# A change to a kernel

A Trainium2 kernel in raw Bass. Each change is traced through the code before it is run; then its result is given, and at the end why.

## The kernel

This version passes the check below. Parts that the changes do not touch are left out, as marked.

~~~python
from contextlib import ExitStack
import numpy as np
import concourse.bass as bass
from concourse import mybir
F32 = mybir.dt.float32
F32R = mybir.dt.float32r
BF16 = mybir.dt.bfloat16
ALU = mybir.AluOpType
ACT = mybir.ActivationFunctionType
AX_X = mybir.AxisListType.X
P = 128
T = 512
NT = T // P
BATCHES = 4
PAIRS = BATCHES // 2
LEAVES, LEAF_W, TREES = 16, 64, 3
M1 = LEAVES * LEAF_W // P
STEPS = TREES * M1
EXPERTS, MLPS = 8, 9
MSTEPS = MLPS * 2
HEADS, DH, SLOTS = 16, 8, 6
NSTATE, NHALF = 16, 2
# ... lines 23 to 25 left out
LAYERS = ["ffn", "mha", "ffn", "moe", "mamba", "moe"]
UNITS = [(kind, batch) for kind in LAYERS for batch in range(2)]
COUNT = {kind: sum(1 for u in UNITS if u[0] == kind) for kind in LAYERS}
COUNT["unit"], COUNT["pair"] = len(UNITS), 1
PART_RUNS = [(0, 3, 0), (3, 2, 1), (5, 1, 2)]
QUADS = HEADS // 4
SLOTS_4 = [(0, 0, 4)] + [(qt, h, n) for qt, n in ((1, 2), (2, 1), (3, 1)) for h in range(0, 4, n)]
# ... lines 33 to 35 left out
def heads_plan():
    early, rate = NS1 + 9, 1.6
    jobs = [("slot", n) for n in range(QUADS * NS1)]
    for quad in range(QUADS):
        jobs.insert((quad + 1) * NS1 + quad + 2, ("turn", quad))
    plan = {-1: jobs[:early]}
    for step in range(NS2):
        at = [int(early + rate * (step + n)) for n in range(2)]
        plan[step] = jobs[at[0]:at[1]]
        if step % STEPS_4 == 5 and step > STEPS_4:
            plan[step].append(("rows", step // STEPS_4 - 1))
    plan[NS2] = [("rows", QUADS - 1)]
    return plan
# ... lines 49 to 66 stand in the diff
MAX_ROW = SLOTS * DH
class Signal:
    def __init__(self, sem, kind, per, step=1):
        self.sem, self.kind, self.per, self.step = sem, kind, per, step
        self.made = 0
    def by(self, instruction):
# ... lines 73 to 79 stand in the diff
def program(nc, A, out):
    with ExitStack() as ctx:
        def sb(name, shape, dt=F32, stack=ctx):
            return stack.enter_context(nc.sbuf_tensor(name, shape, dt))
        def sem(name):
            return ctx.enter_context(nc.semaphore(name))
        bank = ctx.enter_context(nc.psum_tensor("bank", [P, 8, T], F32))
# ... lines 87 to 95 left out
        owT = sb("owT", [P, P])
        out_b = sb("out_b", [P, P])
        half = sb("half", [P, NT, EXPERTS])
        euler = sb("euler", [P, NT, EXPERTS])
# ... lines 100 to 105 stand in the diff
        conv_b, b_dt, d_skip = col[:, 13:15], col[:, 15:17], col[:, 17:19]
        amat = sb("amat", [P, NHALF, NSTATE])
        gate_b = sb("gate_b", [P, EXPERTS])
        tri = sb("tri", [P, EXPERTS, EXPERTS])
        ident = sb("ident", [P, P])
# ... lines 111 to 114 left out
        X = sb("X", [P, 2, NT, P])
# ... lines 116 to 129 left out
        cparts = sb("cparts", [P, NT, 96], BF16)
# ... lines 131 to 135 left out
        stage_m8 = sb("stage_m8", [P, 6 * P], F32, s)
# ... lines 137 to 156 left out
        f_vT = sb("f_vT", [P, T], F32, s)
# ... lines 158 to 160 left out
        f_s = sb("f_s", [P, 5, NT], F32, s)
# ... lines 162 to 174 left out
        rope = sb("rope", [P, 2, T], F32, s)
# ... lines 176 to 187 left out
        n_xp = sb("n_xp", [P, NHALF, T + 4], F32, s)
        n_xc = sb("n_xc", [P, NHALF, T], F32, s)
# ... lines 190 to 202 left out
        n_cv = n_cor = n_hc
        n_abs, n_u, n_ln, n_low, n_pos = n_db, n_h, n_da, n_cs, n_dtx
        stack_dram = nc.dram_tensor("stack_dram", [2, 2, P // 2, HEADS // 2, T], BF16, kind="Internal").ap()
        max_dram = nc.dram_tensor("max_dram", [QUADS, 12, T], BF16, kind="Internal").ap()
        signals = []
        def sig(name, kind, per, step=1):
# ... lines 209 to 214 stand in the diff
        pair_done = sem("pair_done")
        low_done = sem("low_done")
        bias_act = sem("bias_act")
        bias_dve = sem("bias_dve")
        amat_done = sem("amat_done")
        unit_done = sem("unit_done")
# ... lines 221 to 231 left out
        t_sc = sig("t_sc", "ffn", 1)
        t_bit = sig("t_bit", "ffn", 1)
        t_cnt = sig("t_cnt", "ffn", TREES)
        t_sel = sig("t_sel", "ffn", TREES)
# ... lines 236 to 241 left out
        f_s1 = sig("f_s1", "ffn", STEPS)
        f_hi = sig("f_hi", "ffn", STEPS)
        f_lo = sig("f_lo", "ffn", STEPS)
        f_s2 = sig("f_s2", "ffn", STEPS)
        f_evh = sig("f_evh", "ffn", TREES)
        f_evl = sig("f_evl", "ffn", 2)
        f_vtr = sig("f_vtr", "ffn", 1)
        f_vok = sig("f_vok", "ffn", 1)
        f_sco = sig("f_sco", "ffn", NT)
        f_max = sig("f_max", "ffn", NT)
        f_prob = sig("f_prob", "ffn", NT)
        f_ptr = sig("f_ptr", "ffn", NT)
# ... lines 254 to 266 left out
        a_proj = sig("a_proj", "mha", 4)
        a_took = sig("a_took", "mha", 4)
        a_vpr = sig("a_vpr", "mha", 1)
        a_rotd = sig("a_rotd", "mha", 2)
        a_prt = sig("a_prt", "mha", 6)
        a_res = sig("a_res", "mha", 4)
        a_fill = sig("a_fill", "mha", 3)
        a_vok = sig("a_vok", "mha", 1)
        a_wr = sig("a_wr", "mha", 12, 16)
        a_ldq = [sig(f"a_ldq_{n}", "mha", 1, 16) for n in range(2)]
        a_ldk = [sig(f"a_ldk_{n}", "mha", 2, 16) for n in range(2)]
        a_rld = sig("a_rld", "pair", 1, 16)
        a_s1 = sig("a_s1", "mha", QUADS * NS1)
        a_m1 = sig("a_m1", "mha", QUADS * NS1)
        a_mpt = sig("a_mpt", "mha", QUADS)
        a_mtr = sig("a_mtr", "mha", QUADS)
        a_mok = sig("a_mok", "mha", QUADS)
        a_mwr = sig("a_mwr", "mha", QUADS, 16)
        a_mld = [sig(f"a_mld_{n}", "mha", 2, 16) for n in range(QUADS)]
        a_s2 = sig("a_s2", "mha", NS2)
        a_e2 = sig("a_e2", "mha", NS2)
        a_pv = sig("a_pv", "mha", 4 * NT)
        a_osb = sig("a_osb", "mha", 4)
        a_otr = sig("a_otr", "mha", 4)
        a_norm = sig("a_norm", "mha", 4)
        a_ctr = sig("a_ctr", "mha", 1)
        a_cok = sig("a_cok", "mha", 1)
        a_out = sig("a_out", "mha", 1)
# ... lines 295 to 301 stand in the diff
        n_bc1 = sig("n_bc1", "mamba", 1)
        n_bcp = sig("n_bcp", "mamba", 1)
        n_mids = sig("n_mids", "mamba", 1)
# ... lines 305 to 320 left out
        n_hcs = sig("n_hcs", "mamba", 2 * NSTATE)
        n_ya = sig("n_ya", "mamba", 2 * NSTATE)
        n_y = sig("n_y", "mamba", 2)
# ... lines 324 to 333 stand in the diff
            return (4, 5, 2, 3)[i % 4] if i < len(HEADS_PLAN[-1]) - 8 else 4 + i % 2
        def flat(ap):
            return ap.rearrange("p a b -> p (a b)")
        numbers = [x.num for x in (unit_done, x_in, x_out, dve_step)] + [x.sem.num for x in signals]
        assert numbers == list(range(unit_done.num, unit_done.num + len(numbers)))
        block = ctx.enter_context(nc.Block())
        NSMALL = 17
        @block.sync
        def _(sp):
            def load(dst, name, signal, part=slice(None)):
                sp.dma_start(dst, A[name][:, part] if name == "mw" else A[name]).then_inc(arrived[signal], 16)
            load(splits[0][2], "fw1", "fw1_in")
            load(stage_b[:], "bias", "bias_in")
            load(splits[1][2], "fw2", "fw2_in")
            small = [(stage_aw, "aw"), (stage_win, "win"), (stage_rw, "rw")] + \
                    [(t[:], name) for t, name in ((owT, "owT"), (wx, "wx"), (wdt, "wdt"), (wout, "wout"), (col, "col"),
                                                  (amat, "a_log"), (gate_b, "gate_b"), (tri, "tri"), (ident, "ident"),
                                                  (out_b, "out_b"), (cbf, "cbf"), (tree, "tree"), (pick, "pick"))]
            assert len(small) + 1 == NSMALL
            for dst, name in small:
                load(dst, name, "small_in")
            load(stage_m8[:], "mw", "small_in", slice(2 * HALF_MW, None))
            sp.wait_ge(low_done, 1)
            load(stage_ma, "mw", "mwa_in", slice(0, HALF_MW))
            sp.wait_ge(low_done, 2)
            load(stage_mb, "mw", "mwb_in", slice(HALF_MW, 2 * HALF_MW))
            for side, name in enumerate(("q_rows", "k_rows")):
                for odd in range(2):
                    sp.dma_start(stack_dram[side, odd, MAX_ROW:], A[name][:, odd]).then_inc(rows_in, 16)
            sp.wait_ge(rows_in, 64)
            with sp.Fori(0, PAIRS) as j:
                for p in range(2):
                    sp.dma_start(X[:, p], A["x"][bass.ds(j * 2 + p, 1)].rearrange("o t p d -> p (o t) d")) \
                        .then_inc(x_in, 16)
# ... lines 368 to 374 stand in the diff
                            if n == 1:
                                sp.wait_ge(a_ldk[0].sem, a_ldk[0].at(k, 1))
                            a_ldq[n].by(sp.dma_start(a_q[:, pairs], stack_dram[0].rearrange("o r h t -> (o r) h t")[:, pairs]))
                        for quad in range(QUADS):
                            sp.wait_ge(a_mok.sem, a_mok.at(k, quad))
                            a_mwr.by(sp.dma_start(max_dram[quad], a_mT))
                            sp.wait_ge(a_mwr.sem, a_mwr.at(k, quad))
                            for odd in range(2):
                                r = 64 * odd + MAX_ROW
                                a_mld[quad].by(sp.dma_start(a_q[r:r + 3, 2 * quad:2 * quad + 2],
                                                      max_dram[quad].rearrange("(c h o) t -> o c h t", c=3, o=2)[odd]))
# ... lines 386 to 392 stand in the diff
                            for slot, n, part in PART_RUNS:
                                for odd in range(2):
                                    src = a_parts[64 * odd:64 * odd + 64]
# ... lines 396 to 402 stand in the diff
                sp.sem_clear(range(numbers[0], numbers[-1] + 1))
                sp.sem_inc(pair_done, 1)
        @block.gpsimd
# ... lines 406 to 412 stand in the diff
                    return
                kind, p = UNITS[u]
                k = kth[u]
# ... lines 416 to 421 left out
                if stage in EXPS and kind == "moe" and UNITS[u - 1][0] == "moe":
# ... lines 423 to 425 left out
            def hand_over(u, i):
                if u + 1 < NU:
                    prologue(u + 1, stage_at(POOL_STAGES, i, UNITS[u + 1][0]))
            with pool.Fori(0, PAIRS) as j:
                prologue(0, "guess")
                for u, (kind, p) in enumerate(UNITS):
                    k = kth[u]
                    if kind == "ffn":
                        prologue(u + 1, "guess")
                    if kind == "moe":
                        for i in range(MSTEPS):
# ... lines 437 to 439 left out
                            hand_over(u, i)
                    if kind == "mha":
# ... lines 442 to 447 left out
                    if kind == "mamba":
                        n_fill.by(nc.gpsimd.memset(n_xp[:, :, 0:3], 0.0))
# ... lines 450 to 468 left out
        def _(act):
            def arrival(signal):
                act.wait_ge(arrived[signal], 16 * (NSMALL if signal == "small_in" else 1))
            def bias_part(first, src):
                bias_rows = biasw[first:P]
                nc.scalar.activation(bias_rows, src[first:P], ACT.Copy).then_inc(bias_act, 1)
# ... lines 475 to 492 left out
            act.drain().then_inc(setup_done, 1)
            act.wait_ge(setup_done, 3)
            def prologue(j, u, stage):
                if u == NU:
                    return
                kind, p = UNITS[u]
                k = kth[u]
                if stage == "high":
# ... lines 501 to 503 left out
                if stage == "exp 0" and kind == "moe" and UNITS[u - 1][0] != "moe":
# ... lines 505 to 507 left out
                if stage in HEAD_PARTS and kind == "mha":
                    side, c = divmod(HEAD_PARTS.index(stage), 3)
                    if c == 0:
                        act.wait_ge(a_rotd.sem, a_rotd.at(k, side))
                    else:
                        act.wait_ge(a_res.sem, a_res.at(k, 2 * side + c - 1))
                    if side == 1 and c == 0:
# ... lines 515 to 527 stand in the diff
                        f_evh.by(act.activation((f_q, f_k)[t][0][:], bank[:, 3 + t, :], ACT.Copy))
                    if i in (21, 23):
                        probs(j, k, (i - 21) // 2)
                    if i == 23:
# ... lines 532 to 537 stand in the diff
                probs(j, k, 3)
                copy_pT(j, k, 3)
            def probs(j, k, qt):
                act.wait_ge(f_max.sem, f_max.at(k, qt))
                if qt >= 2:
                    act.wait_ge(f_ptr.sem, f_ptr.at(k, qt - 2))
                f_prob.by(act.activation(f_p[:, qt % 2, :], bank[:, 5, :], ACT.Exp, bias=f_s[:, 1, qt:qt + 1],
                                         scale=LEAF_SCALE, accum_out=f_s[:, 2, qt:qt + 1]))
            def copy_pT(j, k, qt):
                act.wait_ge(f_ptr.sem, f_ptr.at(k, qt))
                f_pok.by(act.activation(f_pT[:, :, qt * P:(qt + 1) * P],
                                        bank[:, 6, :].rearrange("p (t q) -> p t q", t=NT), ACT.Copy))
            def moe(j, u, k):
                for i in range(MSTEPS + 1):
                    if i < MSTEPS:
# ... lines 553 to 555 left out
                        m_silu.by(act.activation(m_sl[:, i % 2, :], bank[:, i % 2, :], ACT.Silu))
# ... lines 557 to 561 left out
                    hand_over(j, u, i)
                act.wait_ge(m_s2.sem, m_s2.at(k, MSTEPS - 1))
                m_y.by(act.activation(m_yT[:], bank[:, 6, :], ACT.Copy))
            def mha(j, u, k):
# ... lines 566 to 570 left out
                hand_over(j, u, 5)
                max_rows(k, 0)
                for s_ in range(NS2):
# ... lines 574 to 582 left out
                    for job, n in HEADS_PLAN[s_]:
                        if job == "turn":
                            max_rows(k, n)
                    if s_ > HEAD_LAG + 5:
                        hand_over(j, u, s_ - HEAD_LAG)
# ... lines 588 to 590 left out
            def max_rows(k, quad):
# ... lines 592 to 594 left out
                b = job_bank(HEADS_JOBS.index(("turn", quad)))
# ... lines 596 to 601 left out
            def mamba(j, u, k):
                for m in range(2):
                    act.wait_ge(n_in.sem, n_in.at(k, m))
                    n_xps.by(act.activation(n_xp[:, m, 3:3 + T], bank[:, m, :], ACT.Copy))
                for m in range(2):
# ... lines 607 to 614 stand in the diff
                n_bc1.by(act.activation(n_bc[64:96], bank[64:96, 4, :], ACT.Copy))
                for m in range(2):
                    act.wait_ge(n_dtp.sem, n_dtp.at(k, m))
                    n_abss.by(act.activation(n_abs[:, m, :], bank[:, m, :], ACT.Abs, bias=b_dt[:, m:m + 1]))
# ... lines 619 to 621 left out
                n_lns.by(act.activation(n_ln[:], n_u[:], ACT.Ln, bias=1.0))
                act.wait_ge(n_dts.sem, n_dts.at(k, 0))
                for n in range(NSTATE):
# ... lines 625 to 632 left out
                    hand_over(j, u, n)
            def hand_over(j, u, i):
                if u + 1 < NU:
                    prologue(j, u + 1, stage_at(ACT_STAGES, i, UNITS[u + 1][0]))
            with act.Fori(0, PAIRS) as j:
                for stage in ACT_STAGES.values():
                    prologue(j, 0, stage)
                for u, (kind, p) in enumerate(UNITS):
                    {"ffn": ffn, "moe": moe, "mha": mha, "mamba": mamba}[kind](j, u, kth[u])
                    unit_end(act, j, u)
        @block.vector
        def _(dve):
# ... lines 645 to 658 left out
            V.memset(ve, 1.0).then_inc(setup_done, 1)
            dve.wait_ge(setup_done, 3)
            steps = [0]
            def step(j, ins):
                steps[0] += 1
                ins.then_inc(dve_step, 1)
                dve.wait_ge(dve_step, steps[0])
# ... lines 666 to 670 left out
            def stats(j, src):
                for t in range(NT):
                    ins = V.bn_stats(st[:, t, :], src[:, t, :])
                step(j, ins)
                for t in range(NT):
                    ins = V.bn_aggr(mv[:, t, :], st[:, t, :])
                step(j, ins)
            def prologue(j, u, stage):
# ... lines 679 to 687 left out
                if stage == "rows":
# ... lines 689 to 691 left out
                    for t in range(NT):
                        ins = V.tensor_scalar(xn[:, p, t, :], X[:, p, t, :], mv[:, t, 0:1], rstd[:, t:t + 1],
# ... lines 694 to 702 left out
                if stage == "rms" and kind == "mamba":
# ... lines 704 to 706 left out
                    for t in range(NT):
                        ins = V.tensor_scalar(xm[p][:, t, :], xn[:, p, t, :], rstd[:, t:t + 1], None, ALU.mult)
# ... lines 709 to 711 left out
                    g_xl.by(V.scalar_tensor_tensor(xT[1][:, p, :], bank[:, 7, :], norm_w if kind == "mamba" else 1.0,
                                                   xT[0][:, p, :].bitcast(F32), ALU.mult, ALU.subtract))
# ... lines 714 to 726 left out
                if kind == "moe":
# ... lines 728 to 735 left out
                    if stage == "fourth":
                        ranks(j, cmp[p])
                    if stage == "combine":
                        combine(j)
                    if stage == "row":
# ... lines 741 to 744 left out
            def scores(j):
                step(j, V.tensor_reduce(gsum, gexp, AX_X, ALU.add))
                step(j, V.reciprocal(grec, gsum))
                step(j, V.tensor_tensor(gsc, gexp, per_token(grec), ALU.mult))
                step(j, V.tensor_tensor(gbi, gsc, gate_b[:].unsqueeze(1).to_broadcast([P, NT, EXPERTS]), ALU.add))
            def ranks(j, cmp):
                full = [P, NT, EXPERTS, EXPERTS]
                other = gbi.unsqueeze(2).to_broadcast(full)
                own = gbi.unsqueeze(3).to_broadcast(full)
                V.tensor_tensor(cmp[:, 0], other, own, ALU.is_gt)
                step(j, V.tensor_tensor(cmp[:, 1], other, own, ALU.is_equal))
                step(j, V.tensor_tensor(cmp[:, 1], cmp[:, 1], tri[:].unsqueeze(1).to_broadcast(full), ALU.mult))
                step(j, V.tensor_tensor(cmp[:, 0], cmp[:, 0], cmp[:, 1], ALU.add))
                step(j, V.tensor_reduce(grank, cmp[:, 0], AX_X, ALU.add))
            def combine(j):
                step(j, V.scalar_tensor_tensor(gcmb, grank, 1.5, gsc, ALU.is_lt, ALU.mult))
                step(j, V.tensor_copy(cparts[:, :, 0:8], gcmb))
                step(j, V.tensor_tensor(gr1, gcmb, cparts[:, :, 0:8], ALU.subtract))
                step(j, V.tensor_copy(cparts[:, :, 32:40], gr1))
                step(j, V.tensor_tensor(gr2, gr1, cparts[:, :, 32:40], ALU.subtract))
                e_prt.by(V.tensor_copy(cparts[:, :, 64:72], gr2))
            def add_rows(j, p, src, scale=1.0):
                V.scalar_tensor_tensor(flat(X[:, p]), src, scale, flat(X[:, p]), ALU.mult, ALU.add)
            def ffn(j, u, k, p):
                for i in range(STEPS):
# ... lines 770 to 776 stand in the diff
                        f_evl.by(V.tensor_tensor((f_q, f_k)[t][1][:], bank[:, 3 + t, :], (f_q, f_k)[t][0][:].bitcast(F32),
# ... lines 778 to 794 stand in the diff
                f_max.by(V.tensor_scalar(f_s[:, 1, qt:qt + 1], f_s[:, 0, qt:qt + 1], -LEAF_SCALE, None, ALU.mult))
            def moe(j, u, k, p):
                for i in range(MSTEPS):
# ... lines 798 to 802 left out
                    if e < EXPERTS:
                        m_ts.by(V.tensor_tensor(m_t[:, i % 2, :], m_sl[:, i % 2, :], bank[:, 2 + i % 2, :], ALU.mult))
                        dve.wait_ge(m_ts.sem, m_ts.at(k, i))
                        dve.wait_ge(m_cr.sem, m_cr.at(k, e))
                        m_hs.by(V.tensor_tensor(m_h[:, i % 3, :], m_t[:, i % 2, :], bank[:, 4 + e % 2, :], ALU.mult))
                    else:
                        m_hs.by(V.tensor_tensor(m_h[:, i % 3, :], m_sl[:, i % 2, :], bank[:, 2 + i % 2, :], ALU.mult))
                    hand_over(j, u, i)
                dve.wait_ge(m_ytr.sem, m_ytr.at(k, 0))
                add_rows(j, p, bank[:, 0, :], 0.5)
            def mha(j, u, k, p):
                V.tensor_tensor(X[:, p], X[:, p], out_b[:].unsqueeze(1).to_broadcast([P, NT, P]), ALU.add)
                hand_over(j, u, 0)
                hand_over(j, u, 2)
                dve.wait_ge(a_vpr.sem, a_vpr.at(k, 0))
                a_vok.by(V.tensor_copy(a_v[:, :, :, 0:DH], bank[:, 4, :].rearrange("p (t h d) -> p t h d", t=NT, d=DH)))
                for n, (job, which) in enumerate(HEADS_PLAN[-1]):
                    head_job(j, k, job, which)
                    if n == 4:
                        hand_over(j, u, 6)
                for s_ in range(NS2):
                    for job, which in HEADS_PLAN[s_]:
                        head_job(j, k, job, which)
                    if s_ >= HEAD_LAG + 7:
                        hand_over(j, u, s_ - HEAD_LAG)
# ... lines 828 to 830 left out
            def normalise(j, k, g):
# ... lines 832 to 834 left out
                src = bank[:, job_bank(HEADS_JOBS.index(("rows", g))), :].rearrange("p (t c w) -> p t c w", t=NT, c=4)
                step(j, V.reciprocal(a_rec[:], src[:, :, :, DH]))
                a_norm.by(V.tensor_tensor(a_rows[:, :, 32 * g:32 * g + 32].rearrange("p t (c d) -> p t c d", d=DH),
                                          src[:, :, :, 0:DH], a_rec[:].unsqueeze(3).to_broadcast([P, NT, 4, DH]),
                                          ALU.mult))
            def rotate(j, k, p, side, c):
# ... lines 841 to 845 left out
                a_took.by(V.scalar_tensor_tensor((full, other)[c], bank[:, 7, :], HEAD_SCALE if side == 0 else 1.0,
                                                 rope[:, c, :], ALU.mult, ALU.mult))
                if c == 1:
                    dve.wait_ge(a_took.sem, a_took.at(k, 2 * side + 1))
                    a_rotd.by(V.tensor_tensor(full, full, other, ALU.add))
# ... lines 851 to 853 left out
            def head_job(j, k, job, n):
                if job == "rows":
                    normalise(j, k, n)
                if job == "slot":
                    quad, (qt, h0, nh) = n // NS1, SLOTS_4[n % NS1]
                    w = (qt + 1) * P
                    dve.wait_ge(a_s1.sem, a_s1.at(k, n))
                    src = bank[:, job_bank(HEADS_JOBS.index((job, n))), 0:nh * w].rearrange("p (h w) -> p h w", w=w)
                    a_m1.by(V.tensor_reduce(a_mx[:, quad, qt, h0:h0 + nh], src, AX_X, ALU.max, negate=True))
# ... lines 863 to 868 left out
                step(j, V.tensor_copy(a_mp[:, quad, :, 1, :], a_mr[:]))
                step(j, V.tensor_tensor(a_mx[:, quad], a_mr[:], a_mp[:, quad, :, 1, :], ALU.subtract))
                a_mpt.by(V.tensor_copy(a_mp[:, quad, :, 2, :], a_mx[:, quad]))
# ... lines 872 to 887 stand in the diff
                dve.wait_ge(n_mids.sem, n_mids.at(k, 0))
                step(j, V.tensor_tensor(n_r[64:96], n_r[64:96], n_mid[64:96], ALU.subtract))
                n_bcp.by(V.tensor_copy(n_bc[0:32], n_r[64:96]))
                for m in range(2):
                    dve.wait_ge(n_abss.sem, n_abss.at(k, m))
                    ins = V.tensor_scalar(n_pos[:, m, :], bank[:, m, :], b_dt[:, m:m + 1], 0.0, ALU.add, ALU.max)
                n_poss.by(ins)
                dve.wait_ge(n_us.sem, n_us.at(k, 0))
                dve.wait_ge(n_sil.sem, n_sil.at(k, 3))
                step(j, V.tensor_scalar(n_cor[:], n_u[:], 1.0, -1.0, ALU.add, ALU.add))
                step(j, V.tensor_tensor(n_cor[:], n_u[:], n_cor[:], ALU.subtract))
                dve.wait_ge(n_lns.sem, n_lns.at(k, 0))
                step(j, V.tensor_tensor(n_cor[:], n_cor[:], n_ln[:], ALU.add))
# ... lines 901 to 904 left out
                n_dts.by(V.tensor_tensor(n_dt[:], n_cor[:], n_pos[:], ALU.add))
                dve.wait_ge(n_dts.sem, n_dts.at(k, 0))
                dve.wait_ge(n_sil.sem, n_sil.at(k, 3))
                n_dtxs.by(V.tensor_tensor(n_dtx[:], n_dt[:], n_xc[:], ALU.mult))
                dve.wait_ge(n_dtxs.sem, n_dtxs.at(k, 0))
                for n in range(NSTATE):
                    dve.wait_ge(n_br.sem, n_br.at(k, n))
                    for m in range(NHALF):
# ... lines 913 to 915 left out
                        n_dbs.by(V.tensor_tensor(n_db[:, m, :], n_dtx[:, m, :], bank[:, 4 + n % 2, :], ALU.mult))
                    for m in range(NHALF):
# ... lines 918 to 922 left out
                        n_scan.by(V.tensor_tensor_scan(n_h[:, m, :], n_da[:, m, :], n_db[:, m, :], 0.0,
                                                       ALU.mult, ALU.add))
                    hand_over(j, u, n)
# ... lines 926 to 935 left out
            def hand_over(j, u, i):
                if u + 1 < NU:
                    prologue(j, u + 1, stage_at(DVE_STAGES, i, UNITS[u + 1][0]))
# ... lines 939 to 946 left out
        def _(pe):
            mm = nc.tensor.matmul
            pe.wait_ge(setup_done, 3)
# ... lines 950 to 955 left out
            def rows(dst, src, idn):
                for t in range(NT):
                    ins = nc.tensor.transpose(dst(t), src(t), idn)
                return ins
            def back(b, src):
                return rows(lambda t: bank[:, b, t * P:(t + 1) * P], lambda t: src[:, t * P:(t + 1) * P], ident[:])
            def prologue(j, u, stage):
# ... lines 963 to 970 left out
                if kind == "ffn":
                    if stage == "first":
                        pe.wait_ge(g_xl.sem, g_xl.at(u, 0))
                        t_sc.by(product(bank[0:96, 7, :], [rw[0][:, 0:96], rw[1][:, 0:96]], xs(p)))
                    if stage == "second":
                        pe.wait_ge(t_bit.sem, t_bit.at(k, 0))
                        t_cnt.by(mm(bank[:, 7, :], tree[:, 0, :], dbit[:], start=True, stop=True))
                    if stage in ("third", "fourth"):
                        t = ("third", "fourth").index(stage) + 1
                        pe.wait_ge(t_sel.sem, t_sel.at(k, t - 1))
                        t_cnt.by(mm(bank[:, 7, :], tree[:, t, :], dbit[:], start=True, stop=True))
                if kind == "mha" and stage in HEAD_ROTATIONS:
# ... lines 983 to 988 left out
                if kind == "moe":
                    if stage == "first":
                        pe.wait_ge(g_xl.sem, g_xl.at(u, 0))
                        for t in range(NT):
                            x = [xT[c][:, p, t * P:(t + 1) * P] for c in range(2)]
                            ins = product(bank[:, 7, t * EXPERTS:(t + 1) * EXPERTS], x,
                                          [rw[0][:, 96:104], rw[1][:, 96:104]])
                        e_log.by(ins)
                    if stage == "weights":
                        pe.wait_ge(e_prt.sem, e_prt.at(k, 0))
                        tr = bank[0:96, 7, 0:T // 2].bitcast(BF16)
                        e_tr.by(rows(lambda t: tr[:, t * P:(t + 1) * P], lambda t: cparts[:, t, :], identb))
            def ready(j, u):
                kind, p = UNITS[u]
                pe.wait_ge(g_xl.sem, g_xl.at(u, 0))
            def ffn(j, u, k, p):
                x = xs(p)
                ready(j, u)
                pe.wait_ge(t_sel.sem, t_sel.at(k, TREES - 1))
                for i in range(STEPS + 2):
# ... lines 1009 to 1015 stand in the diff
                    if i >= 2:
                        i2 = i - 2
                        t, m = divmod(i2, M1)
                        acc = bank[:, 3 + t % 2, :]
# ... lines 1020 to 1046 stand in the diff
                else:
                    pe.wait_ge(f_prob.sem, f_prob.at(k, qt - 1))
                f_sco.by(product(bank[:, 5, :], [f_q[c][:, qt * P:(qt + 1) * P] for c in range(2)],
                                 [f_k[c][:] for c in range(2)]))
            def turn(j, k, qt):
                pe.wait_ge(f_prob.sem, f_prob.at(k, qt))
                if qt:
                    pe.wait_ge(f_pok.sem, f_pok.at(k, qt - 1))
                f_ptr.by(rows(lambda t: bank[:, 6, t * P:(t + 1) * P],
# ... lines 1056 to 1061 stand in the diff
                f_pv.by(ins)
            def moe(j, u, k, p):
                x = xs(p)
                ready(j, u)
                pe.wait_ge(e_row.sem, e_row.at(k, 0))
                for i in range(MSTEPS + 3):
                    if i < MSTEPS:
# ... lines 1069 to 1073 left out
                        if m == 0 and e < EXPERTS:
                            if e >= 2:
                                pe.wait_ge(m_hs.sem, m_hs.at(k, i - 3))
                            m_cr.by(mm(bank[:, 4 + e % 2, :], pick[:, e:e + 1].to_broadcast([96, P]), R[0:96, p, 0, :],
                                       start=True, stop=True))
                    if i >= 3:
                        i2 = i - 3
                        e, m = divmod(i2, 2)
                        pe.wait_ge(m_lo.sem, m_lo.at(k, i2))
                        m_s2.by(product(bank[:, 6, :], [mw[c][:, e, 4 + m, :] for c in range(2)],
                                        [m_hh[c][:, i2 % 3, :] for c in range(2)], start=i2 == 0, stop=i2 == MSTEPS - 1))
                    hand_over(j, u, i)
# ... lines 1086 to 1088 left out
                m_ytr.by(back(0, m_yT))
            def mha(j, u, k, p):
                x = xs(p)
                ready(j, u)
                for t in range(NT):
                    ins = product(bank[:, 4, t * P:(t + 1) * P], [xT[c][:, p, t * P:(t + 1) * P] for c in range(2)],
                                  [aw[c][:, 4, :] for c in range(2)])
                a_vpr.by(ins)
                hand_over(j, u, 4)
# ... lines 1098 to 1102 left out
                for s_ in range(NS2 + 3):
                    if s_ < NS2:
# ... lines 1105 to 1110 left out
                        for n in range(2):
# ... lines 1112 to 1115 left out
                            ins = mm(bank[:, b, 0:P], identb, mask_kq, start=False, stop=True)
# ... lines 1117 to 1119 left out
                    if s_ >= 3 and s_ % 2 == 1:
# ... lines 1121 to 1125 left out
                        for c in range(4):
                            ring = (2 * q_ + c // 2) % 4
                            ins = mm(bank[32 * c:32 * c + 32, 6, kt * P:T], a_v[:, kt, 4 * g + c, :],
# ... lines 1129 to 1136 left out
                for t in range(NT):
                    ins = mm(bank[:, 2, t * P:(t + 1) * P], a_o[:, t * P:(t + 1) * P], owT[:], start=True, stop=True)
                a_out.by(ins)
# ... lines 1140 to 1142 left out
            def bank_free(k, i):
                if i < len(HEADS_PLAN[-1]) - 8:
                    i -= 2
                if i >= 2:
                    job, n = HEADS_JOBS[i - 2]
                    signal = {"slot": a_m1, "turn": a_mok, "rows": a_norm}[job]
                    pe.wait_ge(signal.sem, signal.at(k, n))
            def head_job(k, job, n):
# ... lines 1151 to 1153 left out
                if job == "slot":
                    quad, (qt, h0, nh) = n // NS1, SLOTS_4[n % NS1]
                    if quad == 2 and n % NS1 == 0:
                        rows_of_half(k, 1)
                    w = (qt + 1) * P
                    for c in range(nh):
                        h = 4 * quad + h0 + c
                        mm(bank[:, b, c * w:(c + 1) * w], a_q[:, h // 2, qt * P:(qt + 1) * P], a_k[:, h, 0:w],
                           start=True, stop=False)
                        ins = mm(bank[:, b, c * w + qt * P:(c + 1) * w], identb, mask_qk, start=False, stop=True)
                    a_s1.by(ins)
                if job == "turn":
                    pe.wait_ge(a_mpt.sem, a_mpt.at(k, n))
                    tr = bank[0:12, b, 0:T // 2].bitcast(BF16)
                    a_mtr.by(rows(lambda t: tr[:, t * P:(t + 1) * P], lambda t: flat(a_mp[:, n, t]), identb))
                if job == "rows":
                    pe.wait_ge(a_osb.sem, a_osb.at(k, n))
                    a_otr.by(back(b, a_o))
            def mamba(j, u, k, p):
                x = xs(p)
# ... lines 1174 to 1179 stand in the diff
                n_xdb.by(ins)
                pe.wait_ge(n_dtc.sem, n_dtc.at(k, 0))
                for m in range(2):
                    n_dtp.by(mm(bank[:, m, :], wdt[:, m, :], n_dtr[:], start=True, stop=True))
# ... lines 1184 to 1187 left out
                for n in range(NSTATE + 2):
                    if n < NSTATE:
                        if n >= 2:
                            pe.wait_ge(n_dbs.sem, n_dbs.at(k, 2 * n - 3))
                        n_br.by(mm(bank[:, 4 + n % 2, :], pick[:, n:n + 1].to_broadcast([96, P]), n_bc[:],
# ... lines 1193 to 1195 left out
                        n_cr.by(mm(bank[:, n % 2, :], pick[:, 16 + n:17 + n].to_broadcast([96, P]), n_bc[:],
                                   start=True, stop=True))
                    if n >= 2:
                        for m in range(2):
# ... lines 1200 to 1210 stand in the diff
                    prologue(j, u + 1, stage_at(PE_STAGES, i, UNITS[u + 1][0]))
            with pe.Fori(0, PAIRS) as j:
                for stage in PE_STAGES.values():
                    prologue(j, 0, stage)
                for u, (kind, p) in enumerate(UNITS):
                    {"ffn": ffn, "moe": moe, "mha": mha, "mamba": mamba}[kind](j, u, kth[u], p)
# ... lines 1217 to 1225 left out
    rope = np.stack([np.concatenate([cos, cos]), np.concatenate([-sin, sin])], 1)
# ... lines 1227 to 1278 left out
def layouts(a):
# ... lines 1280 to 1287 left out
    fw1, fw2, bias = zeros(P, TREES, M1 * P), zeros(P, TREES, M1, P), const["bias"]
# ... lines 1289 to 1319 left out
    for at, name in ((13, "conv_b"), (15, "b_dt"), (17, "D")):
        col[:, at:at + 2] = a[f"L1_attn_{name}"].reshape(NHALF, P).T
    d["gate_b"] = np.broadcast_to(a["L1_ffn_gate_bias"], (P, EXPERTS))
    d.update(fw1=fw1.reshape(P, -1), fw2=fw2.reshape(P, -1), bias=bias, rw=rw, col=col, mw=mw.reshape(P, -1))
# ... lines 1324 to 1340 left out
~~~

## The check

Each version is built for the chip and then run in the instruction-level simulator with its race detector on. The run must end, and the outputs must be finite and agree with the reference within bounds. A version can fail by a data race, a semaphore race, a deadlock, NaN or inf, wrong values, a read of memory that it has not written, or a refusal by the build. The simulator fills memory that was never written with NaN and refuses most reads of bytes that still belong to an earlier tile.

## Change 1, to the kernel above

~~~diff
--- before.py
+++ after.py
@@ -49,18 +49,28 @@
 HEADS_PLAN = heads_plan()
 HEADS_JOBS = [job for step in sorted(HEADS_PLAN) for job in HEADS_PLAN[step]]
 DVE_STAGES = {0: "stats", 2: "rows", 4: "rms", 6: "low", 8: "first", 10: "second", 12: "third", 13: "scores",
-              14: "fourth", 15: "combine", 16: "k first", 17: "row", 18: "k second", 20: "k rest", 22: "k last"}
+              14: "fourth", 15: "combine", 17: "row"}
 POOL_STAGES = {0: "guess", 3: "rms", 8: "exp 0", 9: "exp 1", 10: "exp 2", 11: "exp 3"}
-ACT_STAGES = {5: "high", 8: "exp 0", 11: "q 0", 13: "q 1", 15: "q 2", 19: "k 0", 21: "k 1", 23: "k 2"}
-PE_STAGES = {4: "turn", 7: "first", 9: "second", 11: "third", 13: "fourth", 15: "k first", 16: "k second",
-             17: "weights"}
+ACT_STAGES = {5: "high", 8: "exp 0"}
+PE_STAGES = {4: "turn", 7: "first", 9: "second", 11: "third", 13: "fourth", 16: "weights"}
+HEAD_DVE_STAGES = {0: "stats", 2: "rows", 6: "low", 7: "first", 9: "second", 10: "third", 11: "fourth", 12: "k first",
+                   14: "k second", 15: "k rest", 16: "k last"}
+HEAD_ACT_STAGES = {5: "high", 10: "q 0", 11: "q 1", 12: "q 2", 15: "k 0", 16: "k 1", 17: "k 2"}
+HEAD_PE_STAGES = {4: "turn", 7: "first", 9: "second", 12: "k first", 14: "k second"}
+FFN_LAG = 7
+ATTEND_AT = {0: [("values", 0)], 1: [("score", 2), ("turn", 1)], 3: [("turn", 2), ("score", 3)],
+             5: [("weigh", 0), ("weigh", 1), ("weigh", 2), ("turn", 3)], 7: [("weigh", 3)]}
 EXPS = [f"exp {t}" for t in range(NT)]
 HEAD_PARTS = [f"{side} {c}" for side in "qk" for c in range(3)]
 HEAD_ROTATIONS = ["first", "second", "k first", "k second"]
 HEAD_RESIDUALS = ["third", "fourth", "k rest", "k last"]
-HEAD_LAG = 8
+HEAD_LAG = 12
 def stage_at(table, i, kind):
     late = ("turn", "high", "low")
+    if kind == "mha" and table is not POOL_STAGES:
+        for own, ahead in ((DVE_STAGES, HEAD_DVE_STAGES), (ACT_STAGES, HEAD_ACT_STAGES), (PE_STAGES, HEAD_PE_STAGES)):
+            if table is own:
+                return ahead.get(i)
     if kind == "mamba":
         table = {n + 2 * (name in late): name for n, name in table.items() if name in late + ("stats", "rows", "rms", "guess")}
     return table.get(i)
@@ -73,7 +83,7 @@
         self.made += 1
         instruction.then_inc(self.sem, self.step)
     def at(self, k, i):
-        assert 0 <= i < self.per and 0 <= k < COUNT[self.kind]
+        assert 0 <= k * self.per + i and i < self.per and k < COUNT[self.kind]
         return (k * self.per + i + 1) * self.step
     def whole(self):
         assert self.made == self.per * COUNT[self.kind], (self.made, self.per, self.kind)
@@ -100,6 +110,7 @@
         wx = sb("wx", [P, NHALF, 96])
         wdt = sb("wdt", [64, NHALF, P])
         wout = sb("wout", [P, NHALF, P])
+        taps = sb("taps", [P, 4, P])
         col = sb("col", [P, 20])
         leaf_thr, node_b, norm_w = (col[:, i:i + 1] for i in range(3))
         conv_w = col[:, 5:13].rearrange("p (m c) -> p m c", m=NHALF)
@@ -209,6 +220,7 @@
             signals.append(Signal(sem(name), kind, per, step))
             return signals[-1]
         arrived = {name: sem(name) for name in ("fw1_in", "bias_in", "fw2_in", "small_in", "mwa_in", "mwb_in")}
+        taps_done = sem("taps_done")
         rows_in = sem("rows_in")
         split_done = sem("split_done")
         setup_done = sem("setup_done")
@@ -295,7 +307,8 @@
         n_in = sig("n_in", "mamba", 4)
         n_fill = sig("n_fill", "mamba", 1)
         n_xps = sig("n_xps", "mamba", 2)
-        n_cvs = sig("n_cvs", "mamba", 2)
+        n_cvs = sig("n_cvs", "mamba", 1)
+        n_cvp = sig("n_cvp", "mamba", 1)
         n_sil = sig("n_sil", "mamba", 4)
         n_xdb = sig("n_xdb", "mamba", 1)
         n_dtc = sig("n_dtc", "mamba", 1)
@@ -324,10 +337,16 @@
         n_o = sig("n_o", "mamba", 1)
         kth = [sum(1 for v in UNITS[:u] if v[0] == UNITS[u][0]) for u in range(len(UNITS))]
         NU = len(UNITS)
+        def runs_on(u):
+            return UNITS[u] == ("ffn", 0)
+        def done_before(u):
+            return 4 * sum(not runs_on(v) for v in range(u))
         def unit_end(eng, j, u):
+            if runs_on(u):
+                return
             eng.drain().then_inc(unit_done, 1)
             if u < NU - 1:
-                eng.wait_ge(unit_done, 4 * (u + 1))
+                eng.wait_ge(unit_done, done_before(u + 1))
             else:
                 eng.wait_ge(pair_done, j + 1)
         def job_bank(i):
@@ -368,7 +387,7 @@
                 for u, (kind, p) in enumerate(UNITS):
                     k = kth[u]
                     if kind == "mha":
-                        sp.wait_ge(unit_done, 4 * u)
+                        sp.wait_ge(unit_done, done_before(u))
                         sp.wait_ge(a_wr.sem, a_wr.at(k, 11))
                         for n in range(2):
                             pairs = slice(4 * n, 4 * n + 4)
@@ -386,7 +405,7 @@
                     if u + 1 < NU and UNITS[u + 1][0] == "mha":
                         k = kth[u + 1]
                         if k == 0:
-                            sp.wait_ge(unit_done, 4 * u)
+                            sp.wait_ge(setup_done, 3)
                             a_rld.by(sp.dma_start(rope[:], A["rope"]))
                         for side in range(2):
                             sp.wait_ge(a_prt.sem, a_prt.at(k, 3 * side + 2))
@@ -396,7 +415,7 @@
                                     src = src[:, part:part + 1].to_broadcast([64, n, T]) if side == 0 else src[:, 0:n]
                                     dst = stack_dram[side, odd, DH * slot:DH * (slot + n)]
                                     a_wr.by(sp.dma_start(dst.rearrange("(c d) h t -> (d h) c t", c=n), src))
-                sp.wait_ge(unit_done, 4 * NU)
+                sp.wait_ge(unit_done, done_before(NU))
                 for p in range(2):
                     sp.dma_start(out[bass.ds(j * 2 + p, 1)].rearrange("o t p d -> p (o t) d"), X[:, p]).then_inc(x_out, 16)
                 sp.wait_ge(x_out, 32)
@@ -406,7 +425,13 @@
         def _(pool):
             pool.memset(half[:], -0.5)
             pool.memset(euler[:], float(np.exp(np.float32(1.0))))
-            pool.memset(cparts[:], 0.0).then_inc(setup_done, 1)
+            pool.memset(cparts[:], 0.0)
+            pool.wait_ge(arrived["small_in"], 16 * NSMALL)
+            for c in range(4):
+                nc.gpsimd.tensor_scalar(taps[:, c, :], ident[:], conv_w[:, 1, c:c + 1], None, ALU.mult) \
+                    .then_inc(taps_done, 1)
+                pool.wait_ge(taps_done, c + 1)
+            pool.drain().then_inc(setup_done, 1)
             pool.wait_ge(setup_done, 3)
             def prologue(u, stage):
                 if u == NU:
@@ -515,13 +540,20 @@
                         act.wait_ge(a_wr.sem, a_wr.at(k, 5))
                     a_prt.by(act.activation(a_parts[:, c, :], a_rot(p)[0], ACT.Copy))
             def ffn(j, u, k):
+                p = UNITS[u][1]
                 for i in range(STEPS + 1):
                     if i < STEPS:
                         act.wait_ge(f_s1.sem, f_s1.at(k, i))
-                        if i >= 4:
+                        if i >= 4 or p == 1:
                             act.wait_ge(f_s2.sem, f_s2.at(k, i - 4))
                         f_hi.by(act.activation(f_h[0][:, i % 4, :], bank[:, i % 3, :], ACT.Relu))
-                    hand_over(j, u, i)
+                    hand_over(j, u, i - FFN_LAG * p)
+                    if p == 1:
+                        if i in (2, 4):
+                            copy_pT(j, k - 1, i // 2)
+                            probs(j, k - 1, i // 2 + 1)
+                        if i == 6:
+                            copy_pT(j, k - 1, 3)
                     if i in (11, 19):
                         t = (11, 19).index(i)
                         act.wait_ge(f_s2.sem, f_s2.at(k, M1 * t + M1 - 1))
@@ -532,6 +564,8 @@
                         copy_pT(j, k, 0)
                 act.wait_ge(f_s2.sem, f_s2.at(k, STEPS - 1))
                 f_evh.by(act.activation(f_vT[:], bank[:, 3, :], ACT.Copy))
+                if p == 0:
+                    return
                 copy_pT(j, k, 1)
                 probs(j, k, 2)
                 copy_pT(j, k, 2)
@@ -607,8 +641,12 @@
                     act.wait_ge(n_in.sem, n_in.at(k, 2 + m))
                     n_sil.by(act.activation(n_sz[:, m, :], bank[:, 2 + m, :], ACT.Silu))
                 for m in range(2):
-                    act.wait_ge(n_cvs.sem, n_cvs.at(k, m))
-                    n_sil.by(act.activation(n_xc[:, m, :], n_cv[:, m, :], ACT.Silu))
+                    if m == 0:
+                        act.wait_ge(n_cvs.sem, n_cvs.at(k, 0))
+                        n_sil.by(act.activation(n_xc[:, m, :], n_cv[:, m, :], ACT.Silu))
+                    else:
+                        act.wait_ge(n_cvp.sem, n_cvp.at(k, 0))
+                        n_sil.by(act.activation(n_xc[:, m, :], bank[:, 5, :], ACT.Silu, bias=conv_b[:, 1:2]))
                 act.activation(lnv, half[:, 0, 0:NT], ACT.Exp)
                 act.wait_ge(n_xdb.sem, n_xdb.at(k, 0))
                 n_dtc.by(act.activation(n_dtr[:], bank[0:64, 4, :], ACT.Copy))
@@ -770,7 +808,14 @@
                     dve.wait_ge(f_hi.sem, f_hi.at(k, i))
                     f_lo.by(V.scalar_tensor_tensor(f_h[1][:, i % 4, :], bank[:, i % 3, :], 0.0,
                                                    f_h[0][:, i % 4, :].bitcast(F32), ALU.max, ALU.subtract))
-                    hand_over(j, u, i)
+                    if p == 1:
+                        if i == 0:
+                            rows_of_v(k - 1)
+                        if i in (1, 3):
+                            score_max(j, k - 1, 2 + i // 2)
+                        if i == 7:
+                            weighted(j, k - 1, 0)
+                    hand_over(j, u, i - FFN_LAG * p)
                     if i in (11, 19):
                         t = (11, 19).index(i)
                         dve.wait_ge(f_evh.sem, f_evh.at(k, t))
@@ -778,17 +823,25 @@
                                                  ALU.subtract))
                     if i in (20, 22):
                         score_max(j, k, (i - 20) // 2)
+                if p == 0:
+                    return
+                hand_over(j, u, STEPS - FFN_LAG)
+                rows_of_v(k)
+                score_max(j, k, 2)
+                score_max(j, k, 3)
+                weighted(j, k, p)
+            def rows_of_v(k):
                 dve.wait_ge(f_vtr.sem, f_vtr.at(k, 0))
                 f_vok.by(V.tensor_copy(f_v[:], bank[:, 3, :].rearrange("p (t d) -> p t d", t=NT)))
-                score_max(j, k, 2)
-                score_max(j, k, 3)
+            def weighted(j, k, p):
                 dve.wait_ge(f_prob.sem, f_prob.at(k, 3))
                 step(j, V.reciprocal(f_s[:, 3, :], f_s[:, 2, :]))
                 step(j, V.tensor_scalar(f_s[:, 4, :], f_s[:, 3, :], 0.5, None, ALU.mult))
                 dve.wait_ge(f_pv.sem, f_pv.at(k, NT - 1))
                 for qt in range(NT):
-                    V.scalar_tensor_tensor(X[:, p, qt, :], bank[:, 4, qt * P:(qt + 1) * P], f_s[:, 4, qt:qt + 1],
-                                           X[:, p, qt, :], ALU.mult, ALU.add)
+                    ins = V.scalar_tensor_tensor(X[:, p, qt, :], bank[:, 4, qt * P:(qt + 1) * P], f_s[:, 4, qt:qt + 1],
+                                                 X[:, p, qt, :], ALU.mult, ALU.add)
+                step(j, ins)
             def score_max(j, k, qt):
                 dve.wait_ge(f_sco.sem, f_sco.at(k, qt))
                 step(j, V.tensor_reduce(f_s[:, 0, qt:qt + 1], bank[:, 5, :], AX_X, ALU.max))
@@ -872,16 +925,15 @@
             def mamba(j, u, k, p):
                 V.tensor_tensor(X[:, p], X[:, p], xn[:, p], ALU.add)
                 dve.wait_ge(n_fill.sem, n_fill.at(k, 0))
-                for m in range(2):
-                    dve.wait_ge(n_xps.sem, n_xps.at(k, m))
-                    step(j, V.tensor_scalar(n_cv[:, m, :], n_xp[:, m, 0:T], conv_w[:, m, 0:1], conv_b[:, m:m + 1],
-                                            ALU.mult, ALU.add))
-                    for c in range(1, 4):
-                        ins = V.scalar_tensor_tensor(n_cv[:, m, :], n_xp[:, m, c:c + T], conv_w[:, m, c:c + 1],
-                                                     n_cv[:, m, :], ALU.mult, ALU.add)
-                        if c < 3:
-                            step(j, ins)
-                    n_cvs.by(ins)
+                dve.wait_ge(n_xps.sem, n_xps.at(k, 0))
+                step(j, V.tensor_scalar(n_cv[:, 0, :], n_xp[:, 0, 0:T], conv_w[:, 0, 0:1], conv_b[:, 0:1],
+                                        ALU.mult, ALU.add))
+                for c in range(1, 4):
+                    ins = V.scalar_tensor_tensor(n_cv[:, 0, :], n_xp[:, 0, c:c + T], conv_w[:, 0, c:c + 1],
+                                                 n_cv[:, 0, :], ALU.mult, ALU.add)
+                    if c < 3:
+                        step(j, ins)
+                n_cvs.by(ins)
                 dve.wait_ge(n_bc1.sem, n_bc1.at(k, 0))
                 step(j, V.tensor_tensor(n_r[64:96], bank[64:96, 4, :], n_bc[64:96], ALU.subtract))
                 n_mids.by(V.tensor_copy(n_mid[64:96], n_r[64:96]))
@@ -1009,7 +1061,7 @@
                     if i < STEPS:
                         t, m = divmod(i, M1)
                         b = bank[:, i % 3, :]
-                        if i >= 3:
+                        if i >= 3 or p == 1:
                             pe.wait_ge(f_lo.sem, f_lo.at(k, i - 3))
                         product(b, [fw1[c][:, t, m * P:(m + 1) * P] for c in range(2)], x, stop=False)
                         f_s1.by(mm(b, b1w[:, t, m * P:(m + 1) * P], R[:, p, t, :], start=False, stop=True))
@@ -1020,27 +1072,28 @@
                         pe.wait_ge(f_lo.sem, f_lo.at(k, i2))
                         if i2 == 2 * M1:
                             pe.wait_ge(f_evl.sem, f_evl.at(k, 0))
+                        if i2 == 0 and p == 1:
+                            pe.wait_ge(f_vok.sem, f_vok.at(k - 1, 0))
                         if m == 0:
                             mm(acc, b2w[:, t, :], R[:, p, t, :], start=True, stop=False)
                         f_s2.by(product(acc, [fw2[c][:, t, m, :] for c in range(2)],
                                         [f_h[c][:, i2 % 4, :] for c in range(2)], start=False, stop=m == M1 - 1))
-                    hand_over(j, u, i)
+                    if p == 1 and i < FFN_LAG + 1:
+                        attend(j, k - 1, ATTEND_AT.get(i, ()))
+                    hand_over(j, u, i - FFN_LAG * p)
                     if i in (21, 23):
                         score(j, k, (i - 21) // 2)
                     if i == 24:
                         turn(j, k, 0)
-                pe.wait_ge(f_evh.sem, f_evh.at(k, 2))
-                f_vtr.by(back(3, f_vT))
-                score(j, k, 2)
-                turn(j, k, 1)
-                turn(j, k, 2)
-                score(j, k, 3)
-                pe.wait_ge(f_vok.sem, f_vok.at(k, 0))
-                weigh(j, k, 0)
-                weigh(j, k, 1)
-                weigh(j, k, 2)
-                turn(j, k, 3)
-                weigh(j, k, 3)
+                if p == 1:
+                    attend(j, k, [item for at in sorted(ATTEND_AT) for item in ATTEND_AT[at]])
+            def attend(j, k, items):
+                for what, qt in items:
+                    if what == "values":
+                        pe.wait_ge(f_evh.sem, f_evh.at(k, 2))
+                        f_vtr.by(back(3, f_vT))
+                    else:
+                        {"score": score, "turn": turn, "weigh": weigh}[what](j, k, qt)
             def score(j, k, qt):
                 if qt == 0:
                     pe.wait_ge(f_evl.sem, f_evl.at(k, 1))
@@ -1056,6 +1109,7 @@
                               lambda t: f_p[:, qt % 2, t * P:(t + 1) * P], ident[:]))
             def weigh(j, k, qt):
                 pe.wait_ge(f_pok.sem, f_pok.at(k, qt))
+                pe.wait_ge(f_vok.sem, f_vok.at(k, 0))
                 for kt in range(NT):
                     ins = mm(bank[:, 4, qt * P:(qt + 1) * P], f_pT[:, kt, qt * P:(qt + 1) * P], f_v[:, kt, :],
                              start=kt == 0, stop=kt == NT - 1)
@@ -1174,6 +1228,11 @@
                 ready(j, u)
                 for n in range(4):
                     n_in.by(product(bank[:, n, :], [win[c][:, n, :] for c in range(2)], x))
+                pe.wait_ge(n_xps.sem, n_xps.at(k, 1))
+                pe.wait_ge(n_fill.sem, n_fill.at(k, 0))
+                for c in range(4):
+                    ins = mm(bank[:, 5, :], taps[:, c, :], n_xp[:, 1, c:c + T], start=c == 0, stop=c == 3)
+                n_cvp.by(ins)
                 for m in range(2):
                     pe.wait_ge(n_sil.sem, n_sil.at(k, 2 + m))
                     ins = mm(bank[0:96, 4, :], wx[:, m, :], n_xc[:, m, :], start=m == 0, stop=m == 1)
@@ -1200,11 +1259,11 @@
                             pe.wait_ge(n_hcs.sem, n_hcs.at(k, 2 * n - 4 + m))
                             n_ya.by(mm(bank[:, 2 + m, :], ident[:], n_hc[:, m, :], start=n == 2, stop=n == NSTATE + 1))
                     hand_over(j, u, n)
-                for m in range(2):
-                    pe.wait_ge(n_y.sem, n_y.at(k, m))
-                    for t in range(NT):
+                pe.wait_ge(n_y.sem, n_y.at(k, 1))
+                for t in range(NT):
+                    for m in range(2):
                         ins = mm(bank[:, 6, t * P:(t + 1) * P], n_db[:, m, t * P:(t + 1) * P], wout[:, m, :],
-                                 start=m == 0 and t == 0, stop=m == 1 and t == NT - 1)
+                                 start=m == 0, stop=m == 1)
                 n_o.by(ins)
             def hand_over(j, u, i):
                 if u + 1 < NU:
~~~

### Trace

**Step 1. Hunks in order.**
1. Stage tables split off for mha; `FFN_LAG = 7`, `ATTEND_AT`, `HEAD_LAG` 8 to 12; `stage_at` picks the mha tables.
2. `Signal.at` accepts a negative `i` that reaches into the previous unit.
3. New SBUF tensor `taps` [P,4,P] F32, 2 KiB per partition; new semaphore `taps_done`.
4. `n_cvs` goes to 1 per unit; new `n_cvp`.
5. `runs_on`, `done_before`: units (ffn, 0) skip the barrier; sp waits renumbered; the `rope` load waits on `setup_done`.
6. Pool builds `taps` in setup.
7. ACT, DVE and PE ffn: the attention tail of batch 0 moves into steps 0 to 7 of batch 1 (banks 3, 4, 5, 6; `f_p`, `f_pT`, `f_v`, `f_s`, `f_h`, `X`).
8. Mamba: conv of half 1 goes to PE in bank 5; the output matmul loops are swapped in bank 6.

**Step 2. Barrier arithmetic.** There are 12 units: ffn0, ffn1, mha0, mha1, ffn0, ffn1, moe0, moe1, mamba0, mamba1, moe0, moe1. `runs_on` holds for u=0 and u=4. After u=1 each engine increments once and waits for `done_before(2)` = 4; after u=2 it waits for 8; `done_before(NU)` = 40. Ten barriers times four engines is 40, so sp's last wait is exact. For mha0 sp waits for 4, which needs units 0 and 1 ended. `taps_done` is made before `unit_done`, so the contiguous `numbers` list is untouched, and `n_cvp` joins it as a signal that `sem_clear` covers.

**Step 3. Signal counts.** `whole()` needs per × 4 for ffn. Over one pair of units `f_prob` is made at 21 and 23 (batch 0), at i=2 and i=4 for `k - 1`, then 4 times: 8. `f_pok` is 1 + 3 + 4 = 8. `f_sco` is 2 + 2 + 4, `f_vtr` 2, `f_pv` 4 + 4. Every `k-1` increment precedes its `k` increment on the same engine, so the thresholds mean what they name.

**Step 4. Ring reuse across the missing barrier.** STEPS = 24. At p=1, i=0, k=1, PE waits `f_lo.at(1, -3)` = 22, which is step 21 of unit 0, the last user of bank 0 (21 % 3 = 0). ACT waits `f_s2.at(1, -4)` = 21, which is step 20, the last reader of `f_h[..][:, 0]`. Both rings divide 24, so the mapping continues. At i=3 the waits fall to `f_lo.at(1,0)` and `f_s2.at(1,-1)`, again the right users. DVE's `f_h[1]` follows `f_hi(i)`. A middle trip, i=12, is as before.

**Step 5. Bank 3.** Unit 0's third tree ends in bank 3. ACT copies it (`f_evh` 2); PE at i=0 waits for that and transposes back into bank 3; DVE at i=0 copies to `f_v` and raises `f_vok`. Can PE's first accumulation of unit 1 (i=2, i2=0) land before the copy? `if i2 == 0 and p == 1: pe.wait_ge(f_vok.sem, f_vok.at(k - 1, 0))` stands before the bias matmul.

**Step 6. Bank 4.** `weigh` writes it at PE i=5 and 7, and DVE's `weighted(j, k - 1, 0)` reads it at i=7. Unit 1 next starts bank 4 at i2=8 (PE i=10), behind `f_lo.at(k, 8)`. DVE issues `f_lo(8)` after `weighted`, which now ends in `step(j, ins)`, a completion wait. The overwrite is ordered.

**Step 7. Banks 5 and 6, `f_p`, `f_pT`, `f_q`.** `score(2)` waits `f_prob(1)`; `turn(1)` waits `f_prob(1)` and `f_pok(0)`. In unit 1, `turn(0)` skips the `f_pok` wait, so could bank 6 still be under ACT's copy 3? It waits `f_prob(k,0)`, which ACT makes at i=21, long after the copy at i=6. `f_q` is overwritten by ACT at i=11 after `f_s2(7)`; PE's last `score(3)` on it was issued at i=3, and the Trainium skill's TensorE page states that matmuls complete in program order. `f_k` follows at 19.

**Step 8. Deadlock in the tail.** PE 1: score 2, turn 1. DVE 1: max 2 after `f_lo(1)`. ACT 2: `f_hi(2)`, copy 1, probs 2. PE 3 needs `f_lo(1)`, issued before that max, then probs 2 and copy 1. DVE 3: max 3. ACT 4 needs `f_s2(0)` from PE 2, then copy 2, probs 3. PE 5 needs `f_lo(3)`; then weigh 0 to 2 and turn 3. ACT 6: copy 3. PE 7 issues `f_s1(7)` before weigh 3, so DVE 7 gets `f_lo(7)` and then `f_pv`. No cycle.

**Step 9. Late prologue stages.** Lag 7 puts mha "third" at step 17, "k second" at 21, "k last" at 23, and ACT "k 2" at 24, inside `range(STEPS + 1)`. DVE 20's max 0 needs PE 21's score, which follows "k second"; that rotation needs DVE's take at 19. ACT 22 "k 0" needs `a_rotd` from DVE 21. ACT 23 "k 1" needs DVE 22's residual, issued before that step's max. For moe, "weights" runs at PE 23 on `e_prt` from DVE 22, made before `score_max`; "row" has the added `hand_over(j, u, STEPS - FFN_LAG)`. From mha, NS2 is not printed, so whether 17 + 12 fits is left open.

**Step 10. `X` and `xT`.** Stats of mha0 run at step 7 through `hand_over(0)`, after `weighted` in the same iteration, with its `step` closing the same-engine read. "turn" is PE step 11, so the later `xT[:, 0]` writes follow unit 0's matmuls.

**Step 11. `rope`.** Its scratch may share bytes with staging. `setup_done` 3 comes after ACT's drain, Pool's drain and DVE's final memset. The old wait already let the load overlap unit 1's ffn, which uses unit 0's buffers. In pair 2 sp has already waited for 40.

**Step 12. `taps`.** Pool waits `small_in` at 16 × 17; all 17 loads precede any sp wait. Operands are SBUF, legal for GpSimd. PE reads after `setup_done` 3, behind `pool.drain()`. `taps[k, c, m]` is the diagonal of `conv_w[:, 1, c]`.

**Step 13. Mamba conv.** PE waits `n_xps(1)` and `n_fill`; columns c to c+511 stay within 515, all written. Start at c=0, stop at c=3; bias is added by ACT's Silu. Next writer of bank 5 is `n_br` for n=1, which has no wait of its own; PE has already passed `n_sil.at(k, 3)`, raised by the Silu that reads bank 5.

**Step 14. Bank 6 output.** Each t now opens with start and closes at m=1 before the next. The PSUM page says `first_mm` clears bits over the whole bank but not data, so finished columns survive. `n_y.at(k, 1)` counts both halves.

**Step 15. Weighing.** No fault was found. The riskiest new access is unit 1's restart of bank 4 against DVE's late read, closed by `f_lo.at(k, 8)` behind `step(j, ins)`. Open are the unprinted aliasing, NS2 and the space total. The forecast is a pass.

Verdict before the run: it passes the check (chance of passing: 84 in 100).

### Result

The version passed the check.

## Why change 1 passed

A near version failed with a data race:

~~~text
RaceCondition: Single-core race (core 0)
WRITE(rope) without proper synchronization with prior op READ(stage_m8) which is DVE instruction #8, but this WRITE is only synchronized with DVE instructions through #3. The current op is SDMA packets on HWDGE queue of SP (qSPDynamicHW) engines 0,1,2,3,4,5,6,7,8,9,10,11,12,13,14,15 (#28 on engine 0).
Prior Instruction I-2141 : DVE TensorTensor wait:S[split_done]>=6 out=[dt.float32r@mw_l_set+6144:[[6912, 128], [1, 768]]] in=[dt.float32@stage_m8_set:[[768, 128], [1, 768]], dt.float32@mw_h_set+6144:[[6912, 128], [1, 768]]] op=AluOpType.subtract  update:S[low_done]++1
[cut]
~~~

From that version to this one:

~~~diff
--- before.py
+++ after.py
@@ -406,5 +406,5 @@
                         k = kth[u + 1]
                         if k == 0:
-                            sp.wait_ge(unit_done, done_before(u))
+                            sp.wait_ge(setup_done, 3)
                             a_rld.by(sp.dma_start(rope[:], A["rope"]))
                         for side in range(2):
~~~

The easiest break was the early `rope` load. With (ffn, 0) no longer counted, `done_before(1)` is 0, because unit 0 is the only unit before u=1. The near version's `sp.wait_ge(unit_done, done_before(u))` at u=1 therefore holds nothing back. Before the change, `4 * u` was 4, one barrier, which every engine reaches only after setup.

The message names the pair: SP's WRITE of `rope` against the READ of `stage_m8` by DVE instruction #8, I-2141, a setup subtract that increments `low_done`. The write was ordered only through DVE #3. That this order came from `sp.wait_ge(low_done, 2)` is likely. The message shows that the two tensors share bytes.

`sp.wait_ge(setup_done, 3)` closes it. DVE's increment rides on `V.memset(ve, 1.0)`, which ends setup on that queue, and a count of 3 also needs the increments after ACT's and Pool's drains. In the second pair the wait is already met, but SP has by then waited for `done_before(NU)` = 40, after the earlier readers of `rope`. The rule, that shared bytes need a wait the last reader has to satisfy, comes from the code and the message. No chip was run.

The trace in hindsight. The forecast was right. Step 11 decided the case: it asked whether `rope` shares bytes with staging and closed it on `setup_done` 3, although its "may share bytes" was a guess that the message later confirmed. It did not note that `done_before(1)` is 0.

On recount, 40 barrier increments, thresholds 22 and 21, 17 small loads and the lagged stages agree with the code.

Step 9's rotation waits rested on left-out lines. The pass settles, for the simulator, its open question whether 17 + 12 fits, along with the space total and the unprinted aliasing that step 15 left open.

To carry over. When a change removes a barrier and renumbers the waits, compute each renumbered threshold at its first use. A value of 0 orders nothing, so any load into bytes shared with setup staging needs a wait that the staging's last reader has to meet.
